# A change to a kernel

A Trainium2 kernel in raw Bass. Each change is traced through the code before it is run; then its result is given, and at the end why.

## The inputs

From the reference program:

~~~python
kernel_name = 'mk_vit_tower_cls_d1_tok_img768_r4_6a9a7d'
~~~

The reference program's inputs, by name, type and shape:

~~~text
x: float32 [32, 3, 84, 84]
cls_tok: float32 [1, 1, 192]
L0_tok_W: float32 [192, 3, 16, 16]
L0_tok_b: float32 [192]
L0_attn_W_attn: float32 [192, 576]
L0_attn_b_attn: float32 [576]
L0_attn_W_proj: float32 [192, 192]
L0_attn_b_proj: float32 [192]
L0_ffn_norm1_w: float32 [192]
L0_ffn_w_qkv: float32 [192, 1152]
L0_ffn_w_out: float32 [768, 192]
L0_ffn_norm2_w: float32 [192]
L0_ffn_w_router: float32 [192, 16]
L0_ffn_w_gate_up: float32 [16, 192, 768]
L0_ffn_w_down: float32 [16, 384, 192]
~~~

## The kernel

This version passes the check below. Parts that the changes do not touch are left out, as marked.

~~~python
from contextlib import ExitStack
import numpy as np
import concourse.bass as bass
from concourse import mybir
F32 = mybir.dt.float32
I32 = mybir.dt.int32
U32 = mybir.dt.uint32
ALU = mybir.AluOpType
ACT = mybir.ActivationFunctionType
AX = mybir.AxisListType
IMAGES, CH, SIDE, PATCH = 32, 3, 84, 16
GRID = SIDE // PATCH
S = GRID * GRID + 1
D = 192
C = 96
PK = CH * PATCH * PATCH // 128
IPT = 4
TILES = IMAGES // IPT
GT = 2
GROUPS = TILES // GT
GI = GT * IPT
CT = GI * S
H1, HD1 = 12, 16
HC = C // HD1
G, R, HD2 = 3, 4, 64
J = HD2 // 2
E, FF, TOPK = 16, 384, 2
TOKENS = IMAGES * S
SLOT_TILES = (TOPK * TOKENS + E * 127) // 128
PADS = (32 - S) * IPT * TILES
MOST = (TOKENS + 127) // 128
TABLE_TILES = E * MOST + 1 + (TOPK * PADS + 127) // 128
LISTED = SLOT_TILES + 2
RT = TILES // 2
RANKS = 512 - 2 * RT * E
LATE_PARTS = 4
LN_EPS, RMS_EPS, MASKED = 1e-5, 1e-6, -1e30
BESIDE = ((("A", 0), ("A", 1)), (("A", 2), ("B", 0)), (("A", 3), ("B", 1)), (("B", 2), ("B", 3)))
_C = {}
_n = 0
for _name, _w in (("pos", D), ("who", 128), ("eye", 128), ("neghalf", GT), ("number", TILES), ("spare", TABLE_TILES),
                  ("mask1", S), ("mask2", S), ("head_of_row", HC),
                  ("group_of_row", G), ("turn", 4 * S), ("before", 128), ("ones", 128),
                  ("unrouted", 1), ("trash", TOPK * TILES), ("expert_slots", E), ("steps", MOST), ("less", E * E),
                  ("iota", E), ("tile_iota", LISTED),
                  ("even_tiles", SLOT_TILES // 2 - 1)):
    _C[_name] = (_n, _w)
    _n += _w
NCONST = _n
NFIRST = _C["mask1"][0]
_F = {}
_n = 0
for _name, _w in (("bcls", D), ("wpatch", PK * D), ("wqkv1", 2 * 3 * D), ("wproj", 2 * D), ("small", 16),
                  ("bprow", D), ("wqk2", 2 * 5 * 2 * C), ("wv2", 2 * D), ("wout", 6 * D), ("wr", 2 * E),
                  ("w2row", D)):
    _F[_name] = (_n, _w)
    _n += _w
NFRONT = _n
GU0 = E * 3 * D
class Buffers:
    pass
def build_tower(nc, xp, fw, cst, wgu, wdn, moe_in, slots, out):
    ctx = ExitStack()
    with ctx:
        def sb(name, shape, dt=F32):
            return ctx.enter_context(nc.sbuf_tensor(name, shape, dt))
        def sem(name):
            return ctx.enter_context(nc.semaphore(name))
        big = sb("experts", [128, E * (3 * D + 4 * FF)])
        front = sb("front", [128, NFRONT])
        ct = sb("constants", [128, NCONST])
# ... lines 72 to 86 left out
        NR = 12 * GT
# ... lines 88 to 90 left out
        ps = [ctx.enter_context(nc.psum_tensor(f"bank{i}", [128, 512], F32)) for i in range(8)]
        def const(name, rows=128):
            a, w = _C[name]
            return ct[0:rows, a:a + w]
        def fview(name, rows=128):
            a, w = _F[name]
            return front[0:rows, a:a + w]
# ... lines 98 to 108 left out
        bcls = fview("bcls", 2)
        arena_end = GU0 + (E // 2) * 4 * FF
        arena0 = (E // 2) * 3 * D
        at = [arena0]
        def carve(n, rows=128):
            a = at[0]
            at[0] += n
            assert at[0] <= arena_end
            return big[0:rows, a:a + n]
        def tokens(n=D):
            return carve(GT * n).rearrange("p (t n) -> p t n", t=GT)
        hand = [(tokens(), tokens(), tokens()) for _ in range(2)]
        def of_group(g, s):
            w = Buffers()
            w.s, w.ps = s, ps[4 * s:4 * s + 4]
            w.hB, w.zB, w.u = hand[g % 2]
            at[0] = (set0, set1)[s]
            return w
        def stage_a(g, s, values):
# ... lines 128 to 133 left out
            w.kbd = carve(2 * GI * HC * S, C).rearrange("p (c i h k) -> p c i h k", c=2, i=GI, h=HC)
            w.vbd = (carve(GI * D) if values is None else values[:, 0:GI * D])\
                .rearrange("p (t i g r d) -> p t i g r d", t=GT, i=IPT, g=G, r=4)
            w.scp = carve(NR * 32)
# ... lines 138 to 140 left out
        def stage_b(g, s, probs, keyed, attended):
# ... lines 142 to 149 left out
            w.s3 = w.sc[0:104, :].rearrange("p (h k) -> p h k", k=S)
            w.p2 = (carve(GT * G * IPT * 32, 104) if probs is None else probs[0:104, :]).rearrange("p (t g i k) -> p t g i k", t=GT, g=G, i=IPT)
            w.pbd = keyed[:, 0:G * GT * CT * 2].rearrange("p (g t i n) -> p g t i n", g=G, t=GT, i=IPT)
            n = GT * 128
# ... lines 154 to 157 left out
        def patches(n):
            if n in (2, 3):
                return attended2[:, (n - 2) * PK * 128:(n - 1) * PK * 128]
            return xt[:, n % 2, :]
        set0 = set1 = at[0]
        A = [stage_a(0, 0, None)]
        set1 = at[0]
        A += [stage_a(1, 1, by_key[:, :]), stage_a(2, 0, None), stage_a(3, 0, None)]
        B = [stage_b(g, 1, probs2[:, :], by_key[:, :], attended2[:, :]) for g in range(GROUPS - 1)]
# ... lines 167 to 169 left out
        def over(n, rows=128):
            a = at[0]
            at[0] += n
            assert at[0] <= NFRONT
            return front[0:rows, a:a + n]
        tb = over(2 * 2).rearrange("p (b n) -> p b n", b=2)
        xin = over(2 * D).rearrange("p (b n) -> p b n", b=2)
        xT = over(2 * 2 * 128, C).rearrange("p (b n) -> p b n", b=2)
        sg = over(2 * FF).rearrange("p (b n) -> p b n", b=2)
        hh = over(2 * FF).rearrange("p (b n) -> p b n", b=2)
        hT = over(2 * FF).rearrange("p (b n) -> p b n", b=2)
        yo = over(2 * D).rearrange("p (b n) -> p b n", b=2)
        top = sb("top", [128, TILES, 8])
# ... lines 183 to 197 left out
        def wide(n, rows=128):
            a = at[0]
            at[0] += n
            assert at[0] <= 2 * PK * 128
            return xt_flat[0:rows, a:a + n]
        over_step = wide(E * MOST).rearrange("p (e m) -> p e m", e=E)
        lessed = wide(E * E).rearrange("p (e f) -> p e f", e=E)
        le = wide(LISTED * E, 1).rearrange("p (j e) -> p j e", e=E)
        skip = wide(LISTED * E, 1).rearrange("p (j e) -> p j e", e=E)
        cnt = sb("count", [128, E])
        etl = sb("expert_tiles", [128, E])
# ... lines 209 to 214 left out
        row = sb("row", [128, 2], I32)
        ef = sb("lists_f", [1, 3 * LISTED + 1])
        ei = sb("lists", [1, 3 * LISTED + 1], I32)
        first_in, consts_in, late_in, early_in = sem("first_in"), sem("consts_in"), sem("late_in"), sem("early_in")
        bias_in = sem("bias_in")
        patch_w_in, attn_w_in, rest_w_in = sem("patch_w_in"), sem("attn_w_in"), sem("rest_w_in")
# ... lines 221 to 257 left out
        wo_done, x2_ready = sem("wo_done"), sem("x2_ready")
        hsum_ready = sem("hsum_ready")
        tokens_out = [sem("tokens_out0"), sem("tokens_out1")]
        mt_done, mt_ready = sem("mt_done"), sem("mt_ready")
        lg_done, lg_ready = sem("lg_done"), sem("lg_ready")
        r_dve, gap_ready, eg_ready = sem("r_dve"), sem("gap_ready"), sem("eg_ready")
        ohs_ready, ranks_done, ranks_read = sem("ohs_ready"), sem("ranks_done"), sem("ranks_read")
        gates_set, idx_ready, eid_ready = sem("gates_set"), sem("idx_ready"), sem("eid_ready")
        scattered, res_out = sem("scattered"), sem("res_out")
        tb_in = [sem("tb_in0"), sem("tb_in1")]
        gathered = [sem("gathered0"), sem("gathered1")]
        xtr_done, xT_ready = sem("xtr_done"), sem("xT_ready")
        gate_done, up_done, sg_ready, hh_ready = sem("gate_done"), sem("up_done"), sem("sg_ready"), sem("hh_ready")
        htr_done, hT_ready, y_done, y_ready = sem("htr_done"), sem("hT_ready"), sem("y_done"), sem("y_ready")
        zeros_out = sem("zeros_out")
        kept, taken = sem("kept"), sem("taken")
        moving, added = sem("moving"), sem("added")
        block = ctx.enter_context(nc.Block())
        def further_pairs(eng):
            return eng.value_load(ei[0:1, 3 * LISTED:3 * LISTED + 1], min_val=0, max_val=SLOT_TILES // 2 - 1)
        def spread_values(copy, w, images, done):
            for i in images:
                for r in range(4):
                    last = copy(w.vbd[32 * r:32 * r + 32, :, i, :, r, :],
                                w.ps[0][32 * i:32 * i + 32, 0:GT * D]
                                .rearrange("p (t g r d) -> p t g r d", t=GT, g=G, r=4)[:, :, :, r, :])
            last.then_inc(done, 1)
        def stages(a_phases, b_phases, routing):
            for (one_stage, one_group), (other_stage, other_group) in BESIDE:
                phases = {"A": a_phases, "B": b_phases}
                for n, (one, other) in enumerate(zip(phases[one_stage], phases[other_stage])):
                    one(one_group)
                    other(other_group)
                    if other_group == GROUPS - 1 and other_stage == "B" and n + 1 in routing:
                        routing[n + 1](0)
        def nothing(g):
            pass
        @block.sync
        def _(sp):
            def load_x(n):
                if n >= 4:
                    sp.wait_ge(patch_done, n - 1 if n >= 6 else n - 3)
                sp.dma_start(patches(n), xp[n]).then_inc(x_in[n % 4], 16)
            def load_front(name, last, done):
                a, b = _F[name][0], sum(_F[last])
                sp.dma_start(front[:, a:b], fw[:, a:b]).then_inc(done, 16)
            load_x(0)
            load_front("bcls", "wpatch", patch_w_in)
            load_x(1)
            load_x(2)
            load_x(3)
            load_front("wqkv1", "small", attn_w_in)
            load_front("bprow", "bprow", bias_in)
            lo = (E // 2) * 4 * FF
            real_rows = moe_in[0:TOKENS, :].rearrange("(t i q) n -> i q t n", i=IPT, q=S)
            def tokens_to_dram(g):
                sp.wait_ge(u_ready[1], g + 1)
                for i in range(IPT):
                    sp.dma_start(real_rows[i][:, g * GT:g * GT + GT, :],
                                 B[g].u[32 * i:32 * i + S, :, :]).then_inc(tokens_out[g % 2], 16)
            for g in range(GROUPS):
                sp.wait_ge(v_done, g + 1)
                if g == 0:
                    continue
                if g < 3:
                    load_x(2 * g + 2)
                    load_x(2 * g + 3)
                if g == 1:
                    load_front("wqk2", "w2row", rest_w_in)
                    sp.wait_ge(fill_set, 3)
                    sp.dma_start(slots.rearrange("(p a) n -> p (a n)", p=128),
                                 empty[:, :, :].rearrange("p a n -> p (a n)")).then_inc(filled, 16)
                    sp.dma_start(moe_in[TOKENS:TOKENS + 128, :], zeros[:, :]).then_inc(zeros_out, 16)
                    sp.dma_start(out[TOKENS:TOKENS + 128, :], zeros[:, :]).then_inc(zeros_out, 16)
                if g == 1:
                    sp.dma_start(big[:, 0:arena0], wdn[:, 0:arena0]).then_inc(early_in, 16)
                for part in ((), (0, 1), (2, 3), (4, 5))[g]:
                    a, w = lo + part * (lo // 6), lo // 6
                    sp.dma_start(big[0:C, GU0 + a:GU0 + a + w], wgu[:, a:a + w]).then_inc(early_in, 16)
                if g == 2:
                    tokens_to_dram(0)
            for g in range(1, GROUPS):
                tokens_to_dram(g)
            dst = out[0:TOKENS, :].rearrange("(t i q) n -> i q t n", i=IPT, q=S)
            sp.wait_ge(hsum_ready, GROUPS)
            for i in range(IPT):
                sp.dma_start(dst[i], hsum[32 * i:32 * i + S, :, :]).then_inc(res_out, 16)
            sp.wait_ge(scattered, 16 * TOPK * TILES)
            sp.wait_ge(filled, 16)
            def load(j, b, gathers):
                if gathers is not None:
                    sp.wait_ge(kept, j - 1)
                    sp.wait_ge(gathered[b], gathers)
                place = sp.value_load(ei[0:1, bass.ds(j + 2 * LISTED, 1)], min_val=0, max_val=E * MOST)
                sp.dma_start(tb[:, b, :], slots[bass.ds(place * 128, 128), :]).then_inc(tb_in[b], 16)
            sp.wait_ge(eid_ready, 1)
            load(0, 0, None)
            load(1, 1, None)
            load(2, 0, 16)
            load(3, 1, 16)
            further = further_pairs(sp)
            with sp.Fori(1, SLOT_TILES // 2) as jj:
                with sp.If(jj <= further):
                    load(jj * 2 + 2, 0, jj * 16 + 16)
                    load(jj * 2 + 3, 1, jj * 16 + 16)
        @block.gpsimd
        def _(pool):
            pool.memset(zeros[:, :], 0.0).then_inc(fill_set, 1)
            pool.memset(empty[:, :, :], 0.0).then_inc(fill_set, 1)
            for g in range(2):
                pool.memset(A[g].vbd, 0.0).then_inc(pads_a, 1)
                pool.memset(A[g].scp.rearrange("p (h k) -> p h k", k=32)[:, :, S:32], 0.0).then_inc(pads_a, 1)
            pool.wait_ge(first_in, 16)
            pool.wait_ge(fill_set, 2)
            pool.tensor_copy(empty[:, :, 1].bitcast(I32), const("spare")).then_inc(fill_set, 1)
            for k in range(TOPK):
                pool.tensor_copy(pay[:, k, :, 1].bitcast(I32), const("number")).then_inc(fill_set, 1)
            def pads(w):
                pool.memset(w.p2, 0.0)
                pool.memset(w.ot2a, 0.0)
                pool.memset(w.ot2b, 0.0)
                pool.memset(w.pbd, 0.0).then_inc(pads_set, 1)
            def rstd(g, n):
                s = (0, 0, 0, 1)[n]
                pool.wait_ge(ve_ready[n], g + 1)
                pool.tensor_tensor(rs[s][:, :], ve[s][:, :], const("neghalf"), ALU.pow).then_inc(rs_ready[n], 1)
            def a1(g):
                w = A[g]
                rstd(g, 0)
            def a2(g):
                w = A[g]
                if g == 0:
                    pool.wait_ge(bias_in, 16)
                pool.wait_ge(z_ready[0], g + 1)
                pool.tensor_tensor(w.h, w.h, bprow.unsqueeze(1).to_broadcast([128, GT, D]), ALU.add).then_inc(hb_ready, 1)
            def a8(g):
                w = A[g]
                rstd(g, 1)
                rstd(g, 2)
            def b1(g):
                w = B[g]
                if B[g].s == 0:
                    pool.wait_ge(patch_done, TILES)
                    pool.wait_ge(proj_done, GROUPS)
                    pads(B[g])
                elif g == 0:
                    pool.wait_ge(o_done, 2)
                    pool.wait_ge(patch_done, 4)
                    pads(B[g])
            def b2(g):
                w = B[g]
                for n in range(5):
                    pool.wait_ge(rope_mul, g * 5 + (n + 1))
                    to = w.kr if n == 0 else w.qr[:, :, :, n - 1, :]
                    pool.tensor_tensor(to, w.tmp[:, n % 2, :, 0], w.tmp[:, n % 2, :, 1], ALU.add).then_inc(rope_add, 1)
                    if n == 0:
# ... lines 414 to 420 left out
            def b6(g):
                w = B[g]
                rstd(g, 3)
                pool.wait_ge(x2_ready, g * 2 + 2)
                pool.tensor_tensor(hsum[:, bass.ds(g * GT, GT), :], w.hB, w.zB, ALU.add).then_inc(hsum_ready, 1)
            def scatter(q):
                pool.wait_ge(filled, 16)
                pool.wait_ge(fill_set, 3 + TOPK)
                pool.wait_ge(gates_set, TOPK * (q + 1))
                pool.wait_ge(idx_ready, q + 1)
                for t in range(RT * q, RT * q + RT):
                    for k in range(TOPK):
                        pool.indirect_dma_start(slots, bass.IndirectOffsetOnAxis(sidx[:, k, t:t + 1], 0),
                                                pay[:, k, t, :], None).then_inc(scattered, 16)
            stages([a1, a2, nothing, nothing, nothing, nothing, nothing, a8],
                   [b1, b2, nothing, nothing, nothing, b6, nothing, nothing], {4: scatter})
            scatter(1)
            pool.wait_ge(tokens_out[0], 2 * 16 * IPT)
            pool.wait_ge(tokens_out[1], 2 * 16 * IPT)
            pool.wait_ge(zeros_out, 32)
            pool.wait_ge(res_out, 16 * IPT)
            pool.wait_ge(eid_ready, 1)
            further = further_pairs(pool)
            def gather(j, b, loads):
                pool.wait_ge(tb_in[b], loads)
                if not isinstance(j, int) or j >= 2:
                    pool.wait_ge(xtr_done, j - 1)
                pool.sem_inc(moving, 1)
                pool.indirect_dma_start(xin[:, b, :], None, moe_in,
                                        bass.IndirectOffsetOnAxis(tb[:, b, 1:2].bitcast(I32), 0)
                                        ).then_inc(gathered[b], 16)
            def add(j, b):
                pool.wait_ge(y_ready, j + 1)
                pool.sem_inc(moving, 1)
                pool.indirect_dma_start(out, bass.IndirectOffsetOnAxis(row[:, b:b + 1], 0),
                                        yo[:, b, :], None, compute_op=ALU.add).then_inc(added, 16)
            def add_pair(jj, between):
                add(jj * 2 - 2, 0)
                between()
                pool.wait_ge(added, jj * 32 - 16)
                add(jj * 2 - 1, 1)
                pool.wait_ge(added, jj * 32)
# ... lines 463 to 465 left out
            gather(3, 1, 32)
            with pool.Fori(1, SLOT_TILES // 2 + 1) as jj:
                with pool.If(jj <= further + 1):
                    with pool.If(jj <= further):
                        gather(jj * 2 + 2, 0, jj * 16 + 32)
                        add_pair(jj, lambda: gather(jj * 2 + 3, 1, jj * 16 + 32))
                    with pool.If(jj == further + 1):
                        add_pair(jj, lambda: None)
        @block.scalar
        def _(act):
            act.dma_start(ct[:, 0:NFIRST], cst[:, 0:NFIRST]).then_inc(first_in, 16)
            act.dma_start(ct[:, NFIRST:], cst[:, NFIRST:]).then_inc(consts_in, 16)
            def a2(g):
                w = A[g]
                act.wait_ge(zt_done, g + 1)
                act.activation(w.fTa, w.ps[1][0:C, :], ACT.Copy).then_inc(zt_ready, 1)
# ... lines 482 to 496 left out
            def a4(g):
                w = A[g]
                act.wait_ge(sub_ready[0], g + 1)
                act.activation(w.s3, w.s3, ACT.Exp, scale=HD1 ** -0.5).then_inc(exp_ready[0], 1)
            def a5(g):
                w = A[g]
                act.wait_ge(pt_done, g * 2 + 1)
                act.activation(w.pT[:, 0:512], w.ps[3][:, :], ACT.Copy).then_inc(pt_ready, 1)
                act.wait_ge(pt_done, g * 2 + 2)
                act.activation(w.pT[:, 512:768], w.ps[0][:, 0:256], ACT.Copy).then_inc(pt_ready, 1)
            def a7(g):
                w = A[g]
                act.wait_ge(ot_done, g + 1)
                for c in range(2):
                    act.activation(w.fTa[:, 256 * c:256 * c + 256], w.ps[2][0:C, 256 * c:256 * c + 256], ACT.Identity,
                                   bias=small[:, 4 + c:5 + c]).then_inc(ot_ready, 1)
            def squares(w, s, ready):
                for t in range(GT):
                    act.wait_ge(*ready(t))
                    act.activation(w.u[:, t, :], w.zB[:, t, :], ACT.Square,
                                   accum_out=ms[s][:, t:t + 1]).then_inc(sq_ready[s], 1)
            def a8(g):
                w = A[g]
                if g >= 2:
                    act.wait_ge(tokens_out[g % 2], 16 * IPT)
                    act.wait_ge(mt_done, g - 1)
                squares(w, 0, lambda t: (z_ready[1], g + 1))
            def b1(g):
                w = B[g]
                act.wait_ge(ut_done, g + 1)
                for c in range(2):
                    act.activation(w.fTb[:, 256 * c:256 * c + 256], w.ps[0][0:C, 256 * c:256 * c + 256], ACT.Identity,
                                   scale=small[:, 6 + c:7 + c]).then_inc(ut_ready, 1)
            def b2(g):
                w = B[g]
                act.wait_ge(v2_done, g + 1)
                act.activation(w.v2.rearrange("p t n -> p (t n)"), w.ps[1][:, 0:GT * D], ACT.Copy).then_inc(v2_ready, 1)
            def b3(g):
                w = B[g]
                act.wait_ge(sub_ready[1], g + 1)
                act.activation(w.sc[0:104, :], w.sc[0:104, :], ACT.Exp, scale=HD2 ** -0.5).then_inc(exp_ready[1], 1)
            def b4(g):
                w = B[g]
                act.wait_ge(pads_set, 1 if B[g].s else 2)
                act.wait_ge(pt2_done, g * 2 + 1)
                for i in range(IPT):
                    rows = slice(32 * i, 32 * i + 32)
                    last = act.activation(w.pbd[rows, 0:2, :, i, :].rearrange("p g t n -> p (g t) n"),
                                          w.ps[2][rows, 0:4 * 104].rearrange("p (a n) -> p a n", a=4), ACT.Copy)
                last.then_inc(pbd_a, 1)
            def b5(g):
                w = B[g]
                act.wait_ge(pv2_done, g * 3 + 1)
                act.activation(w.ot2a[:, :, 0, :].rearrange("p r (i q) -> p r i q", i=IPT)[:, :, :, 0:S],
                               w.ps[0][:, 0:IPT * R * S].rearrange("p (i r q) -> p r i q", i=IPT, r=R),
                               ACT.Copy).then_inc(ot2_a, 1)
                act.wait_ge(pv2_done, g * 3 + 3)
                for t in range(GT):
                    last = act.activation(w.ot2b[:, :, t, :].rearrange("p r (i q) -> p r i q", i=IPT)[:, :, :, 0:S],
                                          w.ps[2][:, CT * t:CT * t + CT].rearrange("p (i r q) -> p r i q", i=IPT, r=2),
                                          ACT.Copy)
                last.then_inc(ot2_a, 1)
            def b6(g):
                w = B[g]
                squares(w, 1, lambda t: (x2_ready, g * 2 + (t + 1)))
            def b7(g):
                w = B[g]
                act.wait_ge(mt_done, g + 1)
                act.activation(w.fTb, w.ps[1][0:C, :], ACT.Copy).then_inc(mt_ready, 1)
            def gate_exp(q):
                act.wait_ge(gap_ready, q + 1)
                act.activation(eg[:, :], gap[:, :], ACT.Exp).then_inc(eg_ready, 1)
            def copy_ranks(q):
                act.wait_ge(ranks_done, q + 1)
                act.activation(ranks[:, :], ps[5][:, RANKS:], ACT.Copy).then_inc(ranks_read, 1)
            stages([nothing, a2, a3, a4, a5, nothing, a7, a8], [b1, b2, b3, b4, b5, b6, b7, nothing],
                   {1: gate_exp, 2: copy_ranks})
            gate_exp(1)
            copy_ranks(1)
            def copy_x(j, b):
                act.wait_ge(xtr_done, j + 1)
                act.activation(xT[:, b, :], ps[6][0:C, 0:256], ACT.Copy).then_inc(xT_ready, 1)
            def silu(j, b):
                act.wait_ge(gate_done, j + 1)
                act.activation(sg[:, b, :], ps[b][:, 0:FF], ACT.Silu).then_inc(sg_ready, 1)
            def copy_h(j, b):
                act.wait_ge(htr_done, j + 1)
                act.activation(hT[:, b, :], ps[4][:, 0:FF], ACT.Copy).then_inc(hT_ready, 1)
            def step(j, b, prior=True):
                if prior:
                    copy_h(j - 1, 1 - b)
                silu(j, b)
                copy_x(j + 1, 1 - b)
            copy_x(0, 0)
            act.wait_ge(lg_ready, GROUPS)
            act.wait_ge(hsum_ready, GROUPS)
            act.wait_ge(tokens_out[0], 2 * 16 * IPT)
            act.wait_ge(tokens_out[1], 2 * 16 * IPT)
            w = (E // 2) * 3 * D // LATE_PARTS
            for n in range(LATE_PARTS):
                a = arena0 + n * w
                act.dma_start(big[:, a:a + w], wdn[:, a:a + w]).then_inc(late_in, 16)
            w = (E // 2) * 4 * FF // (2 * LATE_PARTS)
            for n in range(2 * LATE_PARTS):
                a = n * w
                act.dma_start(big[0:C, GU0 + a:GU0 + a + w], wgu[:, a:a + w]).then_inc(late_in, 16)
            step(0, 0, prior=False)
            step(1, 1)
            act.wait_ge(eid_ready, 1)
            further = further_pairs(act)
            with act.Fori(1, SLOT_TILES // 2 + 1) as jj:
                with act.If(jj <= further + 1):
                    with act.If(jj <= further):
                        step(jj * 2, 0)
                        step(jj * 2 + 1, 1)
                    with act.If(jj == further + 1):
                        copy_h(jj * 2 - 1, 1)
        @block.vector
        def _(dve):
            def layer_stats(g, n, src, ready):
                for t in range(GT):
                    dve.wait_ge(ready, g + 1)
                    dve.bn_stats(st6[:, t, :], src[:, t, :]).then_inc(st_ready[n], 1)
                dve.wait_ge(st_ready[n], g * GT + GT)
                dve.tensor_tensor(mom[:, 0, :], st6[:, :, 1], st6[:, :, 4], ALU.add)
                dve.tensor_tensor(mom[:, 1, :], st6[:, :, 1], st6[:, :, 4], ALU.subtract)
                dve.tensor_tensor(mom[:, 2, :], st6[:, :, 2], st6[:, :, 5], ALU.add).then_inc(mom_ready[n], 1)
                dve.wait_ge(mom_ready[n], g * 2 + 1)
                dve.tensor_scalar(mean[:, :], mom[:, 0, :], 0.5, None, ALU.mult)
                dve.tensor_scalar(mom[:, 2, :], mom[:, 2, :], 1.0 / D, LN_EPS, ALU.mult, ALU.add)
                dve.scalar_tensor_tensor(mom[:, 3, :], mom[:, 1, :], 0.25, mom[:, 1, :],
                                         ALU.mult, ALU.mult).then_inc(mom_ready[n], 1)
                dve.wait_ge(mom_ready[n], g * 2 + 2)
                dve.tensor_tensor(ve[0][:, :], mom[:, 2, :], mom[:, 3, :], ALU.add).then_inc(ve_ready[n], 1)
            def normalise(g, n, src, to):
                dve.wait_ge(rs_ready[n], g + 1)
                for t in range(GT):
                    last = dve.tensor_scalar(to[:, t, :], src[:, t, :], mean[:, t:t + 1], rs[0][:, t:t + 1],
                                             ALU.subtract, ALU.mult)
                last.then_inc(z_ready[n], 1)
            def mean_square(g, n):
                s = n - 2
                dve.wait_ge(sq_ready[s], g * GT + GT)
                dve.tensor_scalar(ve[s][:, :], ms[s][:, :], 1.0 / D, RMS_EPS, ALU.mult, ALU.add)\
                   .then_inc(ve_ready[n], 1)
                dve.wait_ge(rs_ready[n], g + 1)
            def softmax(g, n, w, rows):
                mask = const("mask1" if n == 0 else "mask2", rows)
                s3 = w.s3
                for t in range(GT):
                    dve.wait_ge(s_done[n], g * GT + (t + 1))
                    bank = w.ps[(1 if n == 0 else 0) + t]
                    dve.tensor_tensor(s3[:, 12 * t:12 * t + 12, :],
                                      bank[0:rows, 0:12 * S].rearrange("p (h k) -> p h k", h=12),
# ... lines 651 to 665 left out
            def a1(g):
                w = A[g]
                dve.wait_ge(patch_done, g * GT + GT)
                if g > 0:
                    dve.wait_ge(z_ready[0], g)
                if g >= 2:
                    dve.wait_ge(h1_ready, g)
                dve.tensor_tensor(w.h, w.ps[0][:, 0:GT * D].rearrange("p (t n) -> p t n", t=GT),
                                  base[:, :].unsqueeze(1).to_broadcast([128, GT, D]), ALU.add).then_inc(h_ready, 1)
                layer_stats(g, 0, w.h, h_ready)
                normalise(g, 0, w.h, w.z)
# ... lines 677 to 689 left out
            def a4(g):
                w = A[g]
                softmax(g, 0, w, 128)
            def a6(g):
                w = A[g]
                dve.wait_ge(o_done, g + 1)
                dve.tensor_tensor(w.o1.rearrange("p t (h d) -> p (t h) d", h=H1),
                                  w.ps[1][:, 0:GT * D].rearrange("p (h d) -> p h d", d=HD1),
                                  rc[w.s][:, :].unsqueeze(2).to_broadcast([128, NR, HD1]), ALU.mult).then_inc(o_ready, 1)
            def a8(g):
                w = A[g]
                if g >= 2:
                    dve.wait_ge(hsum_ready, g - 1)
                dve.wait_ge(hb_ready, g + 1)
                dve.wait_ge(proj_done, g + 1)
# ... lines 705 to 712 left out
            def b2(g):
                w = B[g]
                for n in range(5):
                    dve.wait_ge(eo_done, g * 5 + (n + 1))
                    if n >= 2:
                        dve.wait_ge(rope_add, g * 5 + (n - 1))
                    eo = w.ps[(2, 3, 0)[n % 3]][0:C, 0:2 * CT].rearrange("p (e i q) -> p e i q", e=2, i=GI)
                    turn = const("turn", C).rearrange("p (m e q) -> p m e q", m=2, e=2)
                    for m in range(2):
                        last = dve.tensor_tensor(w.tmp[:, n % 2, m], eo,
                                                 turn[:, m].unsqueeze(2).to_broadcast([C, 2, GI, S]), ALU.mult)
                    last.then_inc(rope_mul, 1)
            def b3(g):
                w = B[g]
                softmax(g, 1, w, 104)
                dve.wait_ge(pads_set, 1 if B[g].s else 2)
                for t in range(GT):
                    last = dve.tensor_tensor(
                        w.p2[:, t, :, :, 0:S],
                        w.sc[0:104, t * 12 * S:(t + 1) * 12 * S].rearrange("p (i g k) -> p g i k", i=IPT, g=G),
                        rc[w.s][0:104, 12 * t:12 * t + 12].rearrange("p (i g) -> p g i", i=IPT).unsqueeze(3)
                        .to_broadcast([104, G, IPT, S]), ALU.mult)
                last.then_inc(p2_ready, 1)
            def b4(g):
                w = B[g]
                dve.wait_ge(pt2_done, g * 2 + 2)
                for i in range(IPT):
                    rows = slice(32 * i, 32 * i + 32)
                    last = dve.tensor_copy(w.pbd[rows, 2, :, i, :], w.ps[3][rows, 0:2 * 104].rearrange("p (a n) -> p a n", a=2))
                last.then_inc(pbd_d, 1)
            def b5(g):
                w = B[g]
                dve.wait_ge(pv2_done, g * 3 + 2)
                dve.tensor_copy(w.ot2a[:, :, 1, :].rearrange("p r (i q) -> p r i q", i=IPT)[:, :, :, 0:S],
                                w.ps[1][:, 0:IPT * R * S].rearrange("p (i r q) -> p r i q", i=IPT, r=R)).then_inc(ot2_d, 1)
            def b6(g):
                w = B[g]
                for t in range(GT):
                    dve.wait_ge(wo_done, g * GT + (t + 1))
                    dve.tensor_tensor(w.zB[:, t, :], w.ps[(3, 0)[t]][:, 0:D], w.zB[:, t, :], ALU.add).then_inc(x2_ready, 1)
                mean_square(g, 3)
                for t in range(GT):
                    last = dve.scalar_tensor_tensor(w.u[:, t, :], w.zB[:, t, :], rs[1][:, t:t + 1], w2row,
                                                    ALU.mult, ALU.mult)
                last.then_inc(u_ready[1], 1)
            def b8(g):
                w = B[g]
                dve.wait_ge(lg_done, g + 1)
                dve.tensor_copy(lg[:, bass.ds(g * (GT * E), GT * E)], w.ps[2][:, 0:GT * E]).then_inc(lg_ready, 1)
            done = [0]
            def then(ins):
                done[0] += 1
                ins.then_inc(r_dve, 1)
                dve.wait_ge(r_dve, done[0])
            def choose(q):
                ts = range(RT * q, RT * q + RT)
                tiles = slice(RT * q, RT * q + RT)
                dve.wait_ge(lg_ready, (q + 1) * RT // GT)
                for t in ts:
                    last = dve.max(top[:, t, :], lg[:, t * E:(t + 1) * E])
# ... lines 773 to 783 left out
                dve.tensor_tensor(ohs[:, :, :], oh[:, 0], oh[:, 1], ALU.add).then_inc(ohs_ready, 1)
            def place(q):
                tiles = slice(RT * q, RT * q + RT)
                dve.wait_ge(eg_ready, q + 1)
# ... lines 788 to 806 left out
            stages([a1, nothing, a3, a4, nothing, a6, nothing, a8], [nothing, b2, b3, b4, b5, b6, nothing, b8],
                   {1: choose, 4: place})
            choose(1)
            place(1)
            then(dve.tensor_tensor(cnt[:, :], cum[:, TILES, :], const("expert_slots"), ALU.subtract))
            then(dve.tensor_tensor(over_step, cnt[:, :].unsqueeze(2).to_broadcast([128, E, MOST]),
                                   const("steps").unsqueeze(1).to_broadcast([128, E, MOST]), ALU.is_gt))
            then(dve.tensor_reduce(etl[:, :], over_step, AX.X, ALU.add))
            dve.tensor_scalar(spare[:, :], etl[:, :], -1.0, float(MOST), ALU.mult, ALU.add)
            then(dve.tensor_tensor(lessed, etl[:, :].unsqueeze(1).to_broadcast([128, E, E]),
                                   const("less").rearrange("p (a b) -> p a b", a=E), ALU.mult))
            then(dve.tensor_reduce(est[:, :], lessed, AX.X, ALU.add))
            then(dve.tensor_tensor(een[:, :], est[:, :], etl[:, :], ALU.add))
            then(dve.tensor_tensor(le, een[0:1, :].unsqueeze(1).to_broadcast([1, LISTED, E]),
                                   const("tile_iota", 1).unsqueeze(2).to_broadcast([1, LISTED, E]), ALU.is_le))
            e0, e1, place_of = [ef[:, LISTED * n:LISTED * n + LISTED] for n in range(3)]
# ... lines 823 to 831 left out
            then(dve.tensor_scalar(e1, e0, -1.0, float(E - 1), ALU.mult, ALU.add))
            dve.tensor_copy(ei[:, :], ef[:, :]).then_inc(eid_ready, 1)
            dve.wait_ge(eid_ready, 1)
            further = further_pairs(dve)
            def keep(b, loads):
                dve.wait_ge(tb_in[b], loads)
                dve.tensor_copy(held_gate[:, b:b + 1], tb[:, b, 0:1])
                dve.tensor_copy(held_row[:, b:b + 1], tb[:, b, 1:2].bitcast(I32)).then_inc(kept, 1)
            def gated(j, b):
                dve.wait_ge(up_done, j + 1)
                dve.wait_ge(sg_ready, j + 1)
                dve.tensor_tensor(hh[:, b, :], ps[2 + b][:, 0:FF], sg[:, b, :], ALU.mult).then_inc(hh_ready, 1)
            def take(j, b):
                dve.wait_ge(kept, j + 1)
                if not isinstance(j, int):
                    dve.wait_ge(added, j * 16 - 16)
                dve.tensor_copy(gate[:, b:b + 1], held_gate[:, b:b + 1])
                dve.tensor_copy(row[:, b:b + 1], held_row[:, b:b + 1]).then_inc(taken, 1)
            def scaled_y(j, b):
                dve.wait_ge(y_done, j + 1)
                dve.wait_ge(taken, j + 1)
                dve.tensor_scalar(yo[:, b, :], ps[5][:, 0:D], gate[:, b:b + 1], None, ALU.mult).then_inc(y_ready, 1)
# ... lines 854 to 878 left out
        def _(pe):
            mm = pe.matmul
            def turned(bank, src):
                for t in range(GT):
                    for c in range(2):
                        last = pe.transpose(bank[0:C, 256 * c + 128 * t:256 * c + 128 * t + 128],
                                            src[:, t, C * c:C * c + C], eye)
                return last
            def real(fT, c):
                return fT[:, 256 * c:256 * c + 256].rearrange("p (i q) -> p i q", q=32)[:, :, 0:S]
            def a1(g):
                w = A[g]
                if g >= 2:
                    pe.wait_ge(pt_ready, g * 2)
                for t in range(GT):
                    n = g * GT + t
                    pe.wait_ge(x_in[n % 4], (n // 4 + 1) * 16)
                    for k in range(PK):
                        last = mm(w.ps[0][:, D * t:D * t + D], patches(n)[:, 128 * k:128 * k + 128], wpatch[:, k, :],
                                  start=(k == 0), stop=(k == PK - 1))
                    last.then_inc(patch_done, 1)
            def a2(g):
                w = A[g]
                pe.wait_ge(z_ready[0], g + 1)
                turned(w.ps[1], w.z).then_inc(zt_done, 1)
# ... lines 904 to 925 left out
            def a4(g):
                w = A[g]
                pe.wait_ge(q_ready, g * 2 + 2)
                pe.wait_ge(kbd_ready, g + 1)
                for t in range(GT):
                    for i in range(IPT):
                        for c in range(2):
                            last = mm(w.ps[1 + t][32 * i:32 * i + 32, HC * S * c:HC * S * (c + 1)],
                                      w.q1[:, c, 128 * t + 32 * i:128 * t + 32 * i + 32],
                                      w.kbd[:, c, IPT * t + i].rearrange("p h k -> p (h k)"), start=True, stop=True,
                                      tile_position=(0, 32 * i))
                    last.then_inc(s_done[0], 1)
            def a5(g):
                w = A[g]
                pe.wait_ge(exp_ready[0], g + 1)
                pe.wait_ge(v_a, g + 1)
                pe.wait_ge(v_d, g + 1)
                for n in range(G):
                    for t in range(GT):
                        a = (12 * t + 4 * n) * 32
                        last = pe.transpose(w.ps[(3, 3, 0)[n]][:, 256 * (n % 2) + 128 * t:256 * (n % 2) + 128 * t + 128],
                                            w.scp[:, a:a + 128], eye)
                    if n:
                        last.then_inc(pt_done, 1)
            def a6(g):
                w = A[g]
                pe.wait_ge(pt_ready, g * 2 + 2)
                for t in range(GT):
                    for i in range(IPT):
                        for n in range(G):
                            a = 256 * n + 128 * t + 32 * i
                            last = mm(w.ps[1][32 * i:32 * i + 32, D * t + 64 * n:D * t + 64 * n + 64], w.pT[:, a:a + 32],
                                      w.vbd[:, t, i, n].rearrange("p r d -> p (r d)"), start=True, stop=True,
                                      tile_position=(0, 32 * i))
                last.then_inc(o_done, 1)
            def a7(g):
                w = A[g]
                pe.wait_ge(o_ready, g + 1)
                turned(w.ps[2], w.o1).then_inc(ot_done, 1)
            def a8(g):
                w = A[g]
                pe.wait_ge(ot_ready, g * 2 + 2)
                for t in range(GT):
                    for k in range(2):
                        last = mm(w.ps[3][:, D * t:D * t + D], w.fTa[:, 256 * k + 128 * t:256 * k + 128 * t + 128],
                                  wproj[:, k, :], start=(k == 0), stop=(k == 1))
                last.then_inc(proj_done, 1)
            def b1(g):
                w = B[g]
                pe.wait_ge(u_ready[0], max(g + 1, 2))
                turned(w.ps[0], w.u).then_inc(ut_done, 1)
            def b2(g):
# ... lines 978 to 985 left out
                if g in (1, 2):
                    pe.wait_ge(lg_ready, g)
                for n in range(5):
                    if n >= 3:
# ... lines 990 to 1010 left out
            def b4(g):
                w = B[g]
                pe.wait_ge(p2_ready, g + 1)
                for n in range(G):
                    for t in range(GT):
                        a = (n % 2) * GT * 104 + 104 * t
                        last = pe.transpose(w.ps[(2, 2, 3)[n]][:, a:a + 104], w.p2[:, t, n].rearrange("p i k -> p (i k)"),
                                            eye[0:104, 0:104])
                    if n:
                        last.then_inc(pt2_done, 1)
# ... lines 1021 to 1036 left out
            def b6(g):
                w = B[g]
                pe.wait_ge(ot2_a, g * 2 + 2)
                pe.wait_ge(ot2_d, g + 1)
                for t in range(GT):
                    for k in range(6):
                        last = mm(w.ps[(3, 0)[t]][:, 0:D], w.ot2a[:, k, t, :] if k < R else w.ot2b[:, k - R, t, :],
                                  wout[:, k, :], start=(k == 0), stop=(k == 5))
                    last.then_inc(wo_done, 1)
            def b7(g):
                w = B[g]
                pe.wait_ge(u_ready[1], g + 1)
                turned(w.ps[1], w.u).then_inc(mt_done, 1)
            def b8(g):
                w = B[g]
                pe.wait_ge(mt_ready, g + 1)
                for t in range(GT):
                    for k in range(2):
                        last = mm(w.ps[2][:, E * t:E * t + E], w.fTb[:, 256 * k + 128 * t:256 * k + 128 * t + 128],
                                  wr[:, k, :], start=(k == 0), stop=(k == 1))
                last.then_inc(lg_done, 1)
            pe.wait_ge(first_in, 16)
            pe.wait_ge(patch_w_in, 16)
            mm(ps[0][:, 0:D], const("who", 2), bcls, start=True, stop=True).then_inc(base_done, 1)
            pe.wait_ge(base_ready, 1)
            def ranks(q):
                pe.wait_ge(ohs_ready, q + 1)
                if q == 0:
                    pe.wait_ge(v2_ready, 3)
                flat = ohs[:, :, :].rearrange("p t e -> p (t e)")
                mm(ps[5][:, RANKS:RANKS + RT * E], const("before"), flat, start=True, stop=True)
                mm(ps[5][:, RANKS + RT * E:RANKS + 2 * RT * E], const("ones"), flat,
                   start=True, stop=True).then_inc(ranks_done, 1)
            stages([a1, a2, a3, a4, a5, a6, a7, a8], [b1, b2, b3, b4, b5, b6, b7, b8], {2: ranks})
            ranks(1)
            def x_turn(b, loads):
                pe.wait_ge(gathered[b], loads)
                for c in range(2):
                    last = pe.transpose(ps[6][0:C, 128 * c:128 * c + 128], xin[:, b, C * c:C * c + C], eye)
                last.then_inc(xtr_done, 1)
            def gate_or_up(j, b, e, half, done):
                for k in range(2):
                    last = mm(ps[2 * half + b][:, 0:FF], xT[:, b, 128 * k:128 * k + 128],
                              big[0:C, bass.ds(e * (4 * FF) + (GU0 + 2 * FF * k + FF * half), FF)],
                              start=(k == 0), stop=(k == 1))
                last.then_inc(done, 1)
            def h_turn(j, b):
                pe.wait_ge(hh_ready, j + 1)
                for k in range(3):
                    last = pe.transpose(ps[4][:, 128 * k:128 * k + 128], hh[:, b, 128 * k:128 * k + 128], eye)
                last.then_inc(htr_done, 1)
            def down(j, b, first=False):
                e = pe.value_load(ei[0:1, bass.ds(j, 1)], min_val=0, max_val=E - 1)
                pe.wait_ge(hT_ready, j + 1)
                if not first:
                    pe.wait_ge(y_ready, j)
                for k in range(3):
                    last = mm(ps[5][:, 0:D], hT[:, b, 128 * k:128 * k + 128],
                              big[:, bass.ds(e * (3 * D) + D * k, D)], start=(k == 0), stop=(k == 2))
                last.then_inc(y_done, 1)
            def step(j, b, loads, prior=True, first=False):
                e = pe.value_load(ei[0:1, bass.ds(j + LISTED, 1)], min_val=0, max_val=E - 1)
                with pe.If(e < E // 2):
                    pe.wait_ge(late_in, 16 * 3 * LATE_PARTS)
                if prior:
                    h_turn(j - 1, 1 - b)
                pe.wait_ge(xT_ready, j + 1)
                gate_or_up(j, b, e, 0, gate_done)
                x_turn(1 - b, loads)
                gate_or_up(j, b, e, 1, up_done)
                if prior:
                    down(j - 1, 1 - b, first)
            pe.wait_ge(eid_ready, 1)
            further = further_pairs(pe)
            x_turn(0, 16)
# ... lines 1112 to 1124 left out
    def put(name, a):
        a = np.asarray(a, np.float32)
        at, w = _C[name]
        t[:a.shape[0], at:at + w] = a.reshape(a.shape[0], w)
# ... lines 1129 to 1166 left out
def kernel(x, cls_tok, L0_tok_W, L0_tok_b, L0_attn_W_attn, L0_attn_b_attn, L0_attn_W_proj, L0_attn_b_proj,
# ... lines 1168 to 1178 left out
    def put(name, a):
        at, w = _F[name]
        fw[:a.shape[0], at:at + w] = a.reshape(a.shape[0], w)
    def chunks(a, n):
        return a.reshape(n, a.shape[0] // n, -1).transpose(1, 0, 2)
# ... lines 1184 to 1203 left out
    wgu = f(L0_ffn_w_gate_up).reshape(E, 2, C, 2 * FF)[::-1].transpose(2, 0, 1, 3).reshape(C, -1)
    wdn = f(L0_ffn_w_down).reshape(E, 3, 128, D).transpose(2, 0, 1, 3).reshape(128, -1)
# ... lines 1206 to 1208 left out
    args = [nc.dram_tensor(n, a.shape, F32, kind="ExternalInput").ap() for n, a in arrays.items()]
    moe_in = nc.dram_tensor("moe_in", (TOKENS + 128, D), F32, kind="Internal").ap()
    slots = nc.dram_tensor("slots", (TABLE_TILES * 128, 2), F32, kind="Internal").ap()
    out = nc.dram_tensor("out", (TOKENS + 128, D), F32, kind="ExternalOutput").ap()
# ... lines 1213 to 1216 left out
~~~

## The check

Each version is built for the chip and then run in the instruction-level simulator with its race detector on. The run must end, and the outputs must be finite and agree with the reference within bounds. A version can fail by a data race, a semaphore race, a deadlock, NaN or inf, wrong values, a read of memory that it has not written, or a refusal by the build. The simulator fills memory that was never written with NaN and refuses most reads of bytes that still belong to an earlier tile.

## Change 1, to the kernel above

~~~diff
--- before.py
+++ after.py
@@ -30,7 +30,7 @@
 PADS = (32 - S) * IPT * TILES
 MOST = (TOKENS + 127) // 128
 TABLE_TILES = E * MOST + 1 + (TOPK * PADS + 127) // 128
-LISTED = SLOT_TILES + 2
+LISTED = SLOT_TILES + 5
 RT = TILES // 2
 RANKS = 512 - 2 * RT * E
 LATE_PARTS = 4
@@ -282,6 +282,12 @@
                                 w.ps[0][32 * i:32 * i + 32, 0:GT * D]
                                 .rearrange("p (t g r d) -> p t g r d", t=GT, g=G, r=4)[:, :, :, r, :])
             last.then_inc(done, 1)
+        def load_slots(eng, j, b, gathers=None):
+            if gathers is not None:
+                eng.wait_ge(kept, j - 1)
+                eng.wait_ge(gathered[b], gathers)
+            place = eng.value_load(ei[0:1, bass.ds(j + 2 * LISTED, 1)], min_val=0, max_val=E * MOST)
+            eng.dma_start(tb[:, b, :], slots[bass.ds(place * 128, 128), :]).then_inc(tb_in[b], 16)
         def stages(a_phases, b_phases, routing):
             for (one_stage, one_group), (other_stage, other_group) in BESIDE:
                 phases = {"A": a_phases, "B": b_phases}
@@ -344,22 +350,23 @@
                 sp.dma_start(dst[i], hsum[32 * i:32 * i + S, :, :]).then_inc(res_out, 16)
             sp.wait_ge(scattered, 16 * TOPK * TILES)
             sp.wait_ge(filled, 16)
-            def load(j, b, gathers):
-                if gathers is not None:
-                    sp.wait_ge(kept, j - 1)
-                    sp.wait_ge(gathered[b], gathers)
-                place = sp.value_load(ei[0:1, bass.ds(j + 2 * LISTED, 1)], min_val=0, max_val=E * MOST)
-                sp.dma_start(tb[:, b, :], slots[bass.ds(place * 128, 128), :]).then_inc(tb_in[b], 16)
             sp.wait_ge(eid_ready, 1)
-            load(0, 0, None)
-            load(1, 1, None)
-            load(2, 0, 16)
-            load(3, 1, 16)
-            further = further_pairs(sp)
-            with sp.Fori(1, SLOT_TILES // 2) as jj:
-                with sp.If(jj <= further):
-                    load(jj * 2 + 2, 0, jj * 16 + 16)
-                    load(jj * 2 + 3, 1, jj * 16 + 16)
+            load_slots(sp, 0, 0)
+            load_slots(sp, 1, 1)
+            sp.wait_ge(gathered[0], 16)
+            sp.wait_ge(gathered[1], 16)
+            sp.wait_ge(lg_ready, GROUPS)
+            sp.wait_ge(hsum_ready, GROUPS)
+            sp.wait_ge(tokens_out[0], 2 * 16 * IPT)
+            sp.wait_ge(tokens_out[1], 2 * 16 * IPT)
+            w = (E // 2) * 3 * D // LATE_PARTS
+            for n in range(LATE_PARTS):
+                a = arena0 + n * w
+                sp.dma_start(big[:, a:a + w], wdn[:, a:a + w]).then_inc(late_in, 16)
+            w = (E // 2) * 4 * FF // (2 * LATE_PARTS)
+            for n in range(2 * LATE_PARTS):
+                a = n * w
+                sp.dma_start(big[0:C, GU0 + a:GU0 + a + w], wgu[:, a:a + w]).then_inc(late_in, 16)
         @block.gpsimd
         def _(pool):
             pool.memset(zeros[:, :], 0.0).then_inc(fill_set, 1)
@@ -582,33 +589,23 @@
             def copy_h(j, b):
                 act.wait_ge(htr_done, j + 1)
                 act.activation(hT[:, b, :], ps[4][:, 0:FF], ACT.Copy).then_inc(hT_ready, 1)
-            def step(j, b, prior=True):
+            def step(j, b, gathers, prior=True):
                 if prior:
                     copy_h(j - 1, 1 - b)
                 silu(j, b)
                 copy_x(j + 1, 1 - b)
+                load_slots(act, j + 3, 1 - b, gathers)
+            act.wait_ge(eid_ready, 1)
             copy_x(0, 0)
-            act.wait_ge(lg_ready, GROUPS)
-            act.wait_ge(hsum_ready, GROUPS)
-            act.wait_ge(tokens_out[0], 2 * 16 * IPT)
-            act.wait_ge(tokens_out[1], 2 * 16 * IPT)
-            w = (E // 2) * 3 * D // LATE_PARTS
-            for n in range(LATE_PARTS):
-                a = arena0 + n * w
-                act.dma_start(big[:, a:a + w], wdn[:, a:a + w]).then_inc(late_in, 16)
-            w = (E // 2) * 4 * FF // (2 * LATE_PARTS)
-            for n in range(2 * LATE_PARTS):
-                a = n * w
-                act.dma_start(big[0:C, GU0 + a:GU0 + a + w], wgu[:, a:a + w]).then_inc(late_in, 16)
-            step(0, 0, prior=False)
-            step(1, 1)
-            act.wait_ge(eid_ready, 1)
+            load_slots(act, 2, 0, 16)
+            step(0, 0, 16, prior=False)
+            step(1, 1, 32)
             further = further_pairs(act)
             with act.Fori(1, SLOT_TILES // 2 + 1) as jj:
                 with act.If(jj <= further + 1):
                     with act.If(jj <= further):
-                        step(jj * 2, 0)
-                        step(jj * 2 + 1, 1)
+                        step(jj * 2, 0, jj * 16 + 16)
+                        step(jj * 2 + 1, 1, jj * 16 + 32)
                     with act.If(jj == further + 1):
                         copy_h(jj * 2 - 1, 1)
         @block.vector
~~~

### Trace

1. The diff in order.
- `LISTED` goes from `SLOT_TILES + 2` to `+ 5`. It sizes `tile_iota`, `le`, `skip`, `ef`, `ei` and the offsets into `ei`.
- `load_slots` becomes shared. It touches `ei`, `tb`, `slots`, `kept`, `gathered` and `tb_in`.
- SP keeps loads 0 and 1, drops loads 2 and up, and takes over the twelve late weight DMAs (`late_in`, `big`).
- ACT gains `eid_ready` before `copy_x(0, 0)`, load 2, and load `j + 3` at the end of each `step`. It loses the late DMAs and their four waits.

2. Sizes. S=26, TOKENS=832, SLOT_TILES=(1664+2032)//128=28, MOST=7. `LISTED` goes from 30 to 33. The printed `wide` calls sum to 112+256+528+528=1424 against 2\*6\*128=1536, taking the carve to start at 0. That start, and any further `wide`, would be in left-out lines. `ef` and `ei` grow 36 bytes each and `ct` 12 bytes. `RANKS` does not use `LISTED`. The `tile_iota` contents come from table_of_constants, which is not shown.

3. Highest list index. `further` is at most 13, so the last ACT load is `13*2+1+3 = 30`, below 33. Its place sits at 66+30=96 of 100 entries, and the `further` count is at 99. PE reads expert lists at `j` and `j + LISTED` with j at most 27. Could a place past the used tiles leave the table? The old code already loaded j=2f+3, beyond the N ≤ 2f+2 tiles in use, under the same `max_val=E * MOST`. The new j=2f+4 is one further of the same kind. The formula that bounds it is in left-out lines.

4. Parity and counts. `step(0, 0, 16)` issues j=3, b=1. `step(1, 1, 32)` issues j=4, b=0. At jj=1 come j=5, b=1 with 32, and j=6, b=0 with 48. Buffer 0 gathers are tiles 0,2,4, so reusing it for load 6 needs three gathers, 48. Buffer 1 for load 5 needs gathers 1 and 3, 32. At jj=13: load 29 needs gathers 1..27 odd, 14\*16=224=13\*16+16. Load 30 needs gathers 0..28 even, 15\*16=240=13\*16+32. All agree. `kept >= j - 1` is keep of tile j-2, the previous holder of the buffer.

5. Readers of `tb_in`. `gather(jj*2+2, 0, jj*16+32)` at jj=1 wants 48: loads 0,2,4. `gather(jj*2+3, 1, 48)` wants loads 1,3,5. Both are supplied. Can SP's and ACT's increments mix? Load 2 is issued only after `gathered[0] >= 16`, whose gather itself waited `tb_in[0] >= 16`. Load 3 follows `gathered[1] >= 16`. The DVE wait for each level is covered by `kept`. One DMA per semaphore is in flight, so no threshold can be filled by a different one.

6. `scattered` and `filled` were SP waits, and ACT has neither before it reads `slots`. Does an order survive? SP waits both, issues load 0, `tb_in[0]` releases the Pool gather, and `gathered[0]` releases ACT's load 2. Every ACT load waits a gather, so the chain carries. `ei` is read by ACT after its own `eid_ready` wait, now placed ahead of everything.

7. Late DMAs overwrite the arena `big[:, arena0:]`. On ACT they sat behind ACT's own stage work. On SP, who covers that?
- ACT's `fTb` copy in b7 gives `mt_ready`, which PE waits before b8, then `lg_done`, then `lg_ready >= GROUPS`, which SP waits.
- ACT's `pbd`, `ot2a`, `ot2b` and `pT` copies all feed PE matmuls before the last b8, and PE matmuls complete in program order as the Trainium skill's TensorE page states.
- `squares` writes `u` and signals `sq_ready`, which reaches DVE and then `u_ready`.
- Pool's reads of `hB`, `zB` are under `hsum_ready`; DMA reads of `u` are under both `tokens_out` waits.
- DVE routing work ends in `eid_ready`, which SP has waited.
The order holds without ACT's queue. All of ACT's old explicit waits moved along.

8. `late_in`: 4+8=12 DMAs, 192, and PE waits `16 * 3 * LATE_PARTS` = 192. Only the full total is used, so completion order among them is harmless.

9. Can SP's new `gathered` waits close a cycle with PE's `late_in` wait? Gathers 0 and 1 need `res_out`, `tokens_out`, `zeros_out` (SP issued them earlier) and loads 0 and 1. For j<2 there is no `xtr_done` wait. Pool can issue both with no PE step, so the late weights start before `pe.If(e < E // 2)` must pass.

10. ACT is now in the load path, so a wait there stalls compute. First trips: load 2 follows `copy_x(0)`, which needs `x_turn(0)`; gather 2 needed `xtr_done >= 1` anyway. Load 3 follows `silu(0)` and `copy_x(1)`; PE supplies those with gather 1 alone. It needs kept 2. Load 4 follows `copy_h(0)`, `silu(1)`, `copy_x(2)` and needs gather 2 and kept 3.

11. Middle trip jj=5. ACT step 10 does copy_h(9), silu(10), copy_x(11), load 13. Pool does gather 12 (load 12 came from ACT step 9), add 8, then gather 13, which waits for load 13. Load 13 wants gather 11 and kept 12. Does anything before keep(11) wait for add 9, which Pool issues only after gather 13? `take(10)` waits `added >= 144`, adds 0..8, all before gather 13. `take(11)` waits add 9, so keep(11) must precede take(11), as `take`'s own `kept` wait forces. `scaled_y(9)` needs copy_h(9), ahead of the load on ACT. Step 11's load 14 needs gather 12 and kept 13, and keep(12) may follow take(11), since load 13 has released gather 13 and add 9.

12. The exact placement of `keep` on DVE lies in left-out lines. A keep of tile j+1 no later than the end of DVE step j satisfies every ACT wait; a keep issued only in its own tile's step would not. At the end, load 2f+4 wants kept 2f+3, hence keep(2f+2), while old loads needed only kept 2f+2. The separate `held_gate`/`held_row` and `taken` suggest keeping ahead, but the printed lines do not prove it. `gathered[0] >= f*16+32` is supplied by gather 2f+2.

13. Exit: load 2f+4 is never consumed. It lands in `tb[:, 0]` after gather 2f+2 and keep have read it, so no reader collides. The previous code also left gather 2f+3 without a later reader. For further=0 ACT loads up to 4 and runs `copy_h(1)` at jj=1, consistent.

14. Legality: ACT issues plain copies with a register offset, a queue the Trainium skill's DMA page lists as HWDGE. The dtype is equal on both sides. Argument order in `step(0, 0, 16, prior=False)` matches.

15. Weighing. No printed line gives a race, a wrong count or an index out of bounds. The riskiest new access is ACT's write of `tb`, closed by `eng.wait_ge(kept, j - 1)` with `eng.wait_ge(gathered[b], gathers)`. The remaining danger is a hang if DVE keeps too late or stops short of tile 2f+2, and after that a hidden `wide` overflow. The forecast is a pass.

Verdict before the run: it passes the check (chance of passing: 80 in 100).

### Result

The version failed with a semaphore race.

~~~text
SemaphoreRace: The program ends on core 0 but no engine of the core is ordered after these semaphore increments. Wait for each on core 0 before the program ends (a plain Pool drain also waits for Pool's own DMAs):
  semaphore $207 tb_in0: Activation (I-857) (incremented it to 192)
~~~

## Trying a fix

The message names `tb_in0`, raised to 192 by an Activation instruction, with no engine ordered after it at the end. On buffer 0 the loads are tiles 0, 2, up to `2f+4`, where f is `further`: f+3 loads, so 192 is twelve loads and f is 9. The last Pool gather on that buffer is `2f+2`, waiting for `f*16+32`, here 176. Step 13 saw the unused load but judged only its data. The line that sets it off is `load_slots(act, j + 3, 1 - b, gathers)`, one tile past the old last load. Buffer 1 ends at tile `2f+3`, which Pool waits for. A repair needs a wait for `f*16+48`. At `jj == further + 1` that is `jj*16+32`, and ACT reaches that branch once for every f from 0 to 13.

~~~diff
--- before.py
+++ after.py
@@ -609,4 +609,5 @@
                     with act.If(jj == further + 1):
                         copy_h(jj * 2 - 1, 1)
+                        act.wait_ge(tb_in[0], jj * 16 + 32)
         @block.vector
         def _(dve):
~~~

At f = 9 the branch runs with `jj` 10 and waits for 192, the exact final count; at f = 0 it waits for 48, loads 0, 2 and 4. The load is already issued and depends on nothing after the wait, and `copy_h` stands before it, so no cycle forms. A register-valued threshold is already used by Pool. The remaining risk is a second fault that this one hid, such as wrong values or another unwaited increment. Chance of passing: 90 in 100.

The patched version passed the check.

The run confirms that one wait on `tb_in[0]` at ACT's exit closes the race; a chip was not tried, and the 192 of the message shows only the case of `further` = 9; the other values rest on the count above. It cures the fault and adds no order inside the loop, but keeps a DMA that nobody reads. Another place to mend: the printed PE `step` waits for `late_in` only under `pe.If(e < E // 2)`, as before the change, so routing that uses no such expert would leave it unwaited, unless a left-out line waits for it.

## Why change 1 failed

The rule comes from the message: some engine must be ordered after every increment by a DMA before the program ends. Before the change SP stopped at load 2f+3, and the `gather` waits covered the last load of each buffer.

For a chip the case is unclear. The Trainium skill's DMA page wants a DMA semaphore at 0 at first use; the surplus data itself has no reader.

The trace in hindsight. Step 13 went wrong. It found the exact DMA, "load 2f+4 is never consumed", then asked only whether its write to `tb[:, 0]` meets a reader, and never who waits for its semaphore.

Step 5 checked `tb_in` in one direction, that each wait of `gather` has its load, and only at jj = 1. The difference of 16 between the last total and the last wait was visible before the run.

Step 13's comparison with gather 2f+3 of the old code does not carry over. Pool issues that gather itself, and the message says that a plain Pool drain also waits for Pool's own DMAs. Load 2f+4 is issued by Activation, so no such drain covers it.

The counts in steps 3, 4 and 8 hold. Step 15's "No printed line gives a race" is false, and its list of remaining dangers leaves this one out. The hang feared in steps 12 and 15 did not show: ACT issued load 22, and the patched version ran to its end.

To carry over. When a change moves a prefetch into a loop step and shifts its index, compare the last DMA's semaphore total with the highest wait at exit; an extra load without a consumer still needs an engine ordered after its increment.
